# A change to a kernel

A Trainium2 kernel in raw Bass. Each change is traced through the code before it is run; then its result is given, and at the end why.

## The inputs

The reference program's inputs, by name, type and shape:

~~~text
x: float32 [8, 256, 512]
ctx_2048: float32 [8, 256, 512]
L0_xattn_Wq: float32 [512, 512]
L0_xattn_Wk: float32 [128, 512]
L0_xattn_Wv: float32 [128, 512]
L0_xattn_Wfc: float32 [512, 512]
L0_xattn_bfc: float32 [512]
L0_ffn_gate_weight: float32 [8, 512]
L0_ffn_gate_w: float32 [8, 352, 512]
L0_ffn_up_w: float32 [8, 352, 512]
L0_ffn_down_w: float32 [8, 512, 352]
L0_ffn_sh_gate_w: float32 [704, 512]
L0_ffn_sh_up_w: float32 [704, 512]
L0_ffn_sh_down_w: float32 [512, 704]
~~~

## The kernel

This version passes the check below. Parts that the changes do not touch are left out, as marked.

~~~python
from contextlib import ExitStack
import concourse.bass as bass
from concourse import mybir
F32 = mybir.dt.float32
BF16 = mybir.dt.bfloat16
I32 = mybir.dt.int32
ALU = mybir.AluOpType
ACT = mybir.ActivationFunctionType
AX = mybir.AxisListType
P = 128
D = 512
KD = D // P
BATCH, SEQ = 8, 256
T = BATCH * SEQ
TILES = T // P
HEADS, GROUPS, HD = 32, 8, 16
HPG = HEADS // GROUPS
SCALE = HD ** -0.5
EPS = 1e-5
NE, F = 8, 352
SH = 2
FT = [(0, 128), (128, 128), (256, 96)]
GU_W = KD * 2 * F
DN_W = len(FT) * D
SLOTS = 2 * T // P + NE - 1
BLOCKS, BT = 4, 512
TPB = BT // P
KQ = 1 + KD
PARTS_Q = (0, 0, 1, 1, 0, 2)
PARTS_K = (0, 1, 0, 1, 2, 0)
STACK = len(PARTS_Q) * HD
ROWS = STACK + 3
UH = HEADS // 2
UG = UH // HPG
UNITS = 2 * BATCH
FILLS = 4
VW = 32
EARLY = TILES // 2
PA, PB, PC = SH * EARLY, SLOTS, SH * (TILES - EARLY)
def build(nc, x, ctxT, wqT, wkvT, wfcT, bfc, gwT, wgu, wdn, wdt, out):
    def dram(name, shape, dt=F32):
        return nc.dram_tensor(name, shape, dt, kind="Internal").ap()
    q_parts = dram("q_parts", (3, D, T), BF16)
    k_parts = dram("k_parts", (3, P, T), BF16)
    v_dram = dram("v_dram", (TILES, P, GROUPS * VW))
    v_blocks = v_dram.rearrange("(n a) p c -> n p a c", a=TPB)
    neg_max = dram("neg_max", (UNITS, 3, 2 * UH, P), BF16)
    attn_dram = dram("attn_dram", (BATCH, 2, P, D))
    x2_dram = dram("x2_dram", (TILES, P, D))
    xn2_dram = dram("xn2_dram", (TILES, P, D))
# ... lines 51 to 58 left out
    with ExitStack() as ctx:
        def sb(name, shape, dt=F32):
            return ctx.enter_context(nc.sbuf_tensor("sb_" + name, shape, dt))
        def sem(name):
            return ctx.enter_context(nc.semaphore(name))
        bank = [ctx.enter_context(nc.psum_tensor(f"bank{i}", [P, 512], F32)) for i in range(8)]
# ... lines 65 to 68 left out
        def words(at, n):
            return weights[:, at:at + n]
        q_words, k_words, v_words, p_words = UH * SEQ // 2, UG * SEQ // 2, 2 * UG * VW, 2 * HPG * SEQ
        at = 0
# ... lines 73 to 81 left out
        at = 0
# ... lines 83 to 89 left out
        at = p2_end
# ... lines 91 to 94 left out
        parts = [words(at + s * 768, 768).bitcast(BF16).rearrange("p (s t) -> p s t", s=3) for s in range(2)]
# ... lines 96 to 101 left out
        at = SHGU0 - (KD * D + 4 * D + D)
# ... lines 103 to 114 left out
        def row(i):
            return rows[:, i * D:(i + 1) * D]
# ... lines 117 to 170 left out
        pstep = sem("pstep")
        pool_passed, dve_passed = sem("pool_passed"), sem("dve_passed")
# ... lines 173 to 176 left out
        kq_ready, v_ready, v_free = sem("kq_ready"), sem("v_ready"), sem("v_free")
        part1, rest_done, part3 = sem("part1"), sem("rest_done"), sem("part3")
        parts_st = [sem(f"parts_st{s}") for s in range(2)]
        v_st_dma = [sem(f"v_st_dma{s}") for s in range(2)]
        st_ld = [sem(f"st_ld{s}") for s in range(4)]
        kones = sem("kones")
# ... lines 183 to 189 left out
        attn_st = [sem(f"attn_st{s}") for s in range(2)]
# ... lines 191 to 195 left out
        x2_stored = [sem(f"x2_stored{s}") for s in range(2)]
        xn2_stored = [sem(f"xn2_stored{s}") for s in range(2)]
        lnt_stored = [sem(f"lnt_stored{s}") for s in range(2)]
# ... lines 199 to 209 left out
        y_st = [sem(f"y_st{s}") for s in range(2)]
# ... lines 211 to 216 left out
        GU_BANKS = [(0, 1), (2, 3)]
        Y_BANKS = [4, 5]
        HT_BANK, XT_BANK = 6, 7
        block = ctx.enter_context(nc.Block())
        @block.sync
        def _(sp):
            def load_block(n):
                s = n % 2
                if n >= 2:
                    sp.wait_ge(v_ready, n - 1)
                sp.dma_start(cxT[s], ctxT[n]).then_inc(c_ld[s], 16)
                if n >= 2:
                    sp.wait_ge(xT_ready, TPB * (n - 1))
                sp.dma_start(x_in[s], x_blocks[n]).then_inc(x_ld[s], 16)
            sp.dma_start(wkv_sb, wkvT).then_inc(w_kv, 16)
            load_block(0)
            sp.dma_start(wq_sb, wqT).then_inc(w_q, 16)
            load_block(1)
            load_block(2)
            load_block(3)
            for s in range(2):
                sp.wait_ge(parts_st[s], 16 * BLOCKS * KQ // 2)
                sp.wait_ge(v_st_dma[s], 16 * BLOCKS // 2)
            sp.wait_ge(kq_ready, KQ * BLOCKS)
            def load_unit(b, half, s):
                for i in range(len(PARTS_Q)):
                    sp.dma_start(
                        q_st[s][HD * i:HD * (i + 1)],
                        q_parts[PARTS_Q[i], half * UH * HD:(half + 1) * UH * HD, bass.ds(b * SEQ, SEQ)]
                        .rearrange("(h d) t -> d h t", d=HD)).then_inc(st_ld[s], 16)
                    sp.dma_start(
                        k_st[s][HD * i:HD * (i + 1)],
                        k_parts[PARTS_K[i], half * UG * HD:(half + 1) * UG * HD, bass.ds(b * SEQ, SEQ)]
                        .rearrange("(g d) t -> d g t", d=HD)).then_inc(st_ld[s], 16)
                for kt in range(2):
                    sp.dma_start(v_st[s][:, kt, :, :].rearrange("p g c -> p (g c)"),
                                 v_dram[bass.ds(b * 2 + kt, 1), :, half * UG * VW:(half + 1) * UG * VW]
                                 .rearrange("o p c -> (o p) c")).then_inc(st_ld[s], 16)
            def neg_max_rows(v, s, par, n):
                sp.wait_ge(nm_out[par], 16 * (n + 1))
                sp.dma_start(q_st[s][STACK:ROWS].rearrange("p h t -> p (h t)"),
                             neg_max[bass.ds(v, 1)].rearrange("o s r c -> (o s) (r c)")).then_inc(nm_in[s], 16)
            def store_attn(u, b, half, n):
                sp.wait_ge(attn_done, UG * (u + 1))
                sp.dma_start(attn_dram[bass.ds(b, 1), :, :, half * UG * HPG * HD:(half + 1) * UG * HPG * HD]
                             .rearrange("o q p c -> p (o q) c"), attn_u[half]).then_inc(attn_st[half], 16)
            for u in range(4):
                load_unit(u // 2, u % 2, u % 4)
# ... lines 265 to 274 left out
            with sp.Fori(0, 3) as i:
                sp.dma_start(slot_x_tiles[bass.ds(i * (SLOTS // 3), SLOTS // 3)].rearrange("t p d -> p t d"),
                             zero_row[:].unsqueeze(1).broadcast_to([P, SLOTS // 3, D])).then_inc(zeroed, 16)
                for r in range(4):
                    u = i * 4 + (1 + r)
# ... lines 280 to 282 left out
                    neg_max_rows(i * 4 + (3 + r), (3 + r) % 4, (3 + r) % 2, i * 2 + (3 + r) // 2)
            for u in range(12, 16):
                store_attn(u, u // 2, u % 2, None)
                if u == 12:
                    neg_max_rows(15, 3, 1, 7)
            for s in range(2):
                sp.wait_ge(attn_st[s], 16 * BATCH)
            def load_attn(b, s):
                sp.dma_start(a_in[s], attn_dram[bass.ds(b, 1), s].rearrange("o p d -> (o p) d")).then_inc(a_ld[s], 16)
            def load_res_rows(b, s):
                sp.dma_start(res_in[s], x_tiles[bass.ds(b * 2 + s, 1)].rearrange("o p d -> (o p) d")).then_inc(r_ld[s], 16)
            def load_gate_up(e, s):
                half = GU_W // 2
                sp.dma_start(weights[:, bass.ds(e * GU_W + (GU0 + s * half), half)],
                             wgu[bass.ds(e, 1), :, s * half:(s + 1) * half].rearrange("o p n -> (o p) n")
                             ).then_inc(w_routed, 16)
            def tile_of(dram_tiles, t):
                return dram_tiles[bass.ds(t, 1)].rearrange("o p d -> (o p) d")
            def store_lnT(t, s):
                sp.wait_ge(lnt_evac, t + 1)
                sp.dma_start(tile_of(xnT_dram, t), lnT[s]).then_inc(lnt_stored[s], 16)
            def store_x2(t, s):
                sp.wait_ge(x2_done, t + 1)
                sp.dma_start(tile_of(x2_dram, t), x2_sb[s]).then_inc(x2_stored[s], 16)
            def store_xn2(t, s):
                sp.wait_ge(ln2_done, t + 1)
                sp.dma_start(tile_of(xn2_dram, t), xn2_sb[s]).then_inc(xn2_stored[s], 16)
            for s in range(2):
                load_attn(0, s)
# ... lines 312 to 321 left out
            def token_tile(i, s, more=True):
                if more:
                    sp.wait_ge(ota_ready, i * 2 + (s + 2))
                    load_attn(i + (1 + s), 1 - s)
                store_lnT(i * 2 + s - 2, s)
                store_x2(i * 2 + s, s)
                load_res_rows(i + 1, s)
                load_gate_up(i, s)
                store_xn2(i * 2 + s, s)
            LAST_PAIR = TILES // 2 - 2
# ... lines 332 to 338 left out
                store_x2(t, t % 2)
                load_gate_up(NE - 1, t % 2)
                store_xn2(t, t % 2)
            for t in range(TILES - 2, TILES):
                store_lnT(t, t % 2)
            for s in range(2):
                sp.wait_ge(lnt_stored[s], 16 * TILES // 2)
                sp.wait_ge(x2_stored[s], 16 * TILES // 2)
                sp.wait_ge(xn2_stored[s], 16 * TILES // 2)
            def load_shared(t, s):
                sp.dma_start(xT[s], tile_of(xnT_dram, t)).then_inc(sx_ld[s], 16)
                sp.dma_start(tok_in[s], tile_of(x2_dram, t)).then_inc(x2_ld[s], 16)
            def store_base(t, s):
                sp.wait_ge(y_evac, t + 1)
                sp.dma_start(tile_of(x2_dram, t), tok_in[s]).then_inc(base_st[s], 16)
            def load_scatter(t):
                s = t % 2
                if t == 0:
                    sp.wait_ge(slots_done, 1)
                if t >= 2:
                    sp.wait_ge(sc_st[s], 32 * (t // 2))
                sp.dma_start(mid[s], xn2_dram[t]).then_inc(sc_ld[s], 16)
            def load_down(e):
                dn = DN0 + e * DN_W
                sp.dma_start(words(dn, 2 * D), wdn[e]).then_inc(w_routed, 16)
                sp.dma_start(words(dn + 2 * D, D)[0:FT[2][1]], wdt[e]).then_inc(w_routed, 16)
            def load_slots(n, s):
                sp.dma_start(tok_in[s], tile_of(slot_x_tiles, n)).then_inc(slot_ld[s], 16)
# ... lines 367 to 381 left out
            def store_slots(n, s):
                sp.wait_ge(y_evac, YB0 + 1 + n)
                sp.dma_start(tile_of(slot_y_tiles, n), mid[s]).then_inc(y_st[s], 16)
            sp.wait_ge(base_st[1], 16 * EARLY // 2)
            load_slots(1, 1)
# ... lines 387 to 395 left out
            def load_late(m, s):
                sp.dma_start(xT[s], tile_of(xnT_dram, m + EARLY)).then_inc(sx_ld[s], 16)
            def load_res(t, s):
                sp.dma_start(tok_in[s], tile_of(x2_dram, t)).then_inc(cx2_ld[s], 16)
            def store_out(t, q, s):
                sp.wait_ge(out_done, q + 1)
                sp.dma_start(tile_of(out_tiles, t), late[s]).then_inc(out_st[s], 16)
# ... lines 403 to 423 left out
        def _(pool):
            def select(out_, pattern, op, base_, mult_):
                nc.gpsimd.affine_select(out=out_, in_=out_, compare_op=op, fill=0.0, base=base_,
                                        pattern=pattern, channel_multiplier=mult_).then_inc(pstep, 1)
            nc.gpsimd.memset(zero_row[:], 0.0).then_inc(consts, 1)
            for s in range(2):
                nc.gpsimd.memset(v_blk[s], 0.0)
            nc.gpsimd.memset(ident[:], 1.0)
            nc.gpsimd.memset(tri[:], 1.0)
            nc.gpsimd.memset(lower[:], 1.0)
            nc.gpsimd.memset(ones[:], 1.0).then_inc(pstep, 1)
            pool.wait_ge(pstep, 1)
            for s in range(2):
                nc.gpsimd.memset(v_blk[s][:, :, :, HD:HD + 1], 1.0).then_inc(pstep, 1)
            select(ident[:], [[-1, P]], ALU.is_equal, 0, 1)
            select(tri[:], [[1, P]], ALU.is_gt, 0, -1)
            select(lower[:], [[1, NE], [-1, NE]], ALU.is_gt, 0, 0)
            nc.gpsimd.iota(iota_f[:], [[1, SLOTS + 1]], base=0, channel_multiplier=0,
                           allow_small_or_imprecise_dtypes=True).then_inc(pstep, 1)
            pool.wait_ge(pstep, 7)
            nc.gpsimd.engine_nop().then_inc(consts, 1)
            def cut(n, i, s, l):
                par = (KQ * s + l) % 2
                pool.wait_ge(rest_done, KQ * n + (KQ + l + 1))
                pool.sem_inc(pool_passed, 1)
                nc.gpsimd.tensor_copy(parts[par][:, 1, :], rest[par]).then_inc(pstep, 1)
                pool.wait_ge(pstep, KQ * n + (7 + l + 1))
                nc.gpsimd.tensor_tensor(parts[par][:, 2, :], rest[par], parts[par][:, 1, :],
                                        ALU.subtract).then_inc(part3, 1)
                pool.wait_ge(part3, KQ * n + (l + 1))
                pool.sem_inc(pool_passed, 1)
                dst = k_parts if l == 0 else q_parts[:, (l - 1) * P:l * P]
                nc.gpsimd.dma_start(dst[:, :, bass.ds(n * BT, BT)].rearrange("s p t -> p s t"),
                                    parts[par]).then_inc(parts_st[par], 16)
            with pool.Fori(0, BLOCKS // 2) as i:
                for s in range(2):
                    for l in range(KQ):
                        cut(i * 2 + s, i, s, l)
            pool.wait_ge(kq_ready, KQ * BLOCKS)
            for s in range(4):
                nc.gpsimd.memset(k_st[s][STACK:ROWS], 1.0).then_inc(kones, 1)
            pstep0 = 7 + KQ * BLOCKS
            def cut_max(v, par):
                pool.wait_ge(nm_rest_done, v + 1)
                pool.sem_inc(pool_passed, 1)
                nc.gpsimd.tensor_copy(nm[par][:, 1, :], nm_rest[par]).then_inc(pstep, 1)
                pool.wait_ge(pstep, v + (pstep0 + 1))
                nc.gpsimd.tensor_tensor(nm[par][:, 2, :], nm_rest[par], nm[par][:, 1, :],
                                        ALU.subtract).then_inc(nm_done, 1)
                pool.wait_ge(nm_done, v + 1)
                pool.sem_inc(pool_passed, 1)
                nc.gpsimd.dma_start(neg_max[bass.ds(v, 1)].rearrange("o s r c -> r (o s) c"),
                                    nm[par]).then_inc(nm_out[par], 16)
            with pool.Fori(0, UNITS // 2) as i:
                for s in range(2):
                    cut_max(i * 2 + s, s)
            pool.wait_ge(w_fc, 32)
            with pool.Fori(0, TILES // 2) as i:
                for s in range(2):
                    pool.wait_ge(r_ld[s], i * 16 + 16)
                    nc.gpsimd.tensor_tensor(res_in[s], res_in[s], bfc_sb, ALU.add).then_inc(xb_done, 1)
            pool.wait_ge(slots_done, 1)
            pool.wait_ge(zeroed, 3 * 16)
            for t in range(TILES):
                s = t % 2
                pool.wait_ge(sc_ld[s], 16 * (t // 2 + 1))
                for idx in (p1_i, p2_i):
                    nc.gpsimd.indirect_dma_start(
                        out=slot_x, out_offset=bass.IndirectOffsetOnAxis(ap=idx[:, t:t + 1], axis=0),
                        in_=mid[s], in_offset=None).then_inc(sc_st[s], 16)
            for s in range(2):
                pool.wait_ge(y_st[s], 16 * ((SLOTS + 1 - s) // 2))
            for q in range(2 * EARLY):
                s = q % 2
                t = q // 2 + s * EARLY
                if q >= 2:
                    pool.wait_ge(out_st[s], 16 * (q // 2))
                for buf, idx in ((mid[s], p1_i), (late[s], p2_i)):
                    nc.gpsimd.indirect_dma_start(
                        out=buf, out_offset=None, in_=slot_y,
                        in_offset=bass.IndirectOffsetOnAxis(ap=idx[:, t:t + 1], axis=0)).then_inc(gat_ld[s], 16)
        @block.scalar
        def _(act):
            act.wait_ge(consts, 2)
            def cut_first(n, i, s, l):
                par, uses = (KQ * s + l) % 2, (KQ * s + l) // 2
                act.wait_ge(kq_ready, KQ * n + (l + 1))
                act.wait_ge(parts_st[par], i * (16 * KQ) + 16 * uses)
                nc.scalar.copy(parts[par][:, 0, :], bank[l][:]).then_inc(part1, 1)
            with act.Fori(0, BLOCKS // 2) as i:
                for s in range(2):
                    n = i * 2 + s
                    act.wait_ge(var_done, n + 1)
                    nc.scalar.activation(std[:], var_e[:], ACT.Sqrt).then_inc(std_done, 1)
                    cut_first(n, i, s, 0)
                    act.wait_ge(v_ready, n + 1)
                    act.wait_ge(v_st_dma[s], i * 16)
                    nc.scalar.copy(v_blk[s][:, :, :, 0:HD],
                                   bank[5][:].rearrange("p (a g c) -> p a g c", a=TPB, g=GROUPS)).then_inc(v_free, 1)
                    for a in range(TPB):
                        act.wait_ge(xT_ready, n * TPB + (a + 1))
                        nc.scalar.copy(xnT[s][:, :, a * P:(a + 1) * P],
                                       bank[6 + a % 2][:].rearrange("p (k t) -> p k t", k=KD)).then_inc(xT_free, 1)
                    act.wait_ge(v_free, n + 2)
                    act.dma_start(v_blocks[bass.ds(n, 1)].rearrange("o p a c -> (o p) a c"),
                                  v_blk[s].rearrange("p a g c -> p a (g c)")).then_inc(v_st_dma[s], 16)
                    for l in range(1, KQ):
                        cut_first(n, i, s, l)
            def attn_act(G, fill_G=True, first=False, evac=True, par=0):
                if fill_G:
                    for f in range(FILLS):
                        kt, pair = f // 2, f % 2
                        act.wait_ge(st_ready, G * FILLS + (f + 1))
                        if f == 0 and not first:
                            act.wait_ge(pv_ready, G - 1)
                        nc.scalar.activation(probs[par][:, kt, pair * 512:(pair + 1) * 512], bank[2 + f][:], ACT.Exp,
                                             scale=SCALE).then_inc(exp_done, 1)
                if evac:
                    act.wait_ge(pv_ready, G)
                    if not first:
                        act.wait_ge(ot_ready, G - 2)
                    nc.scalar.copy(o_raw[1 - par], bank[6][:, 0:SEQ]).then_inc(pv_evac, 1)
            for G in range(UG):
                attn_act(G, first=(G < 3), evac=(G > 0), par=G % 2)
            with act.Fori(0, 3) as i:
                for r in range(4 * UG):
                    attn_act(i * (4 * UG) + (UG + r), par=r % 2)
            with act.Fori(0, 3) as i:
                for j in range(UG):
                    attn_act(i * UG + (13 * UG + j), par=j % 2)
            attn_act(UNITS * UG, fill_G=False, par=0)
            def ot_evac(t, s):
                act.wait_ge(ota_ready, t + 1)
                nc.scalar.copy(oT[s], bank[s][:].rearrange("p (k t) -> p k t", k=KD)).then_inc(ota_evac, 1)
            def lnt_out(t, s, stored):
                act.wait_ge(lnt_ready, t + 1)
                act.wait_ge(lnt_stored[s], stored * 16)
                nc.scalar.copy(lnT[s], bank[4 + s][:]).then_inc(lnt_evac, 1)
            def gate_out(t, s):
                act.wait_ge(gate_ready, t + 1)
                nc.scalar.copy(logits[:, bass.ds(t, 1), :], bank[6 + s][:, 0:NE].unsqueeze(1)).then_inc(gate_evac, 1)
            def std2(t):
                act.wait_ge(var2_done, t + 1)
                nc.scalar.activation(std[:, 0:1], var_e[:, 0:1], ACT.Sqrt).then_inc(std2_done, 1)
            ot_evac(0, 0)
            for t in range(2):
                ot_evac(t + 1, (t + 1) % 2)
                std2(t)
            with act.Fori(1, TILES // 2 - 1) as i:
                for s in range(2):
                    lnt_out(i * 2 + s - 2, s, i - 1)
# ... lines 575 to 583 left out
            for t in range(TILES - 2, TILES):
                lnt_out(t, t % 2, t // 2)
                gate_out(t, t % 2)
            act.wait_ge(soft_in, 1)
            nc.scalar.activation(score[:], score[:], ACT.Exp).then_inc(soft_exp, 1)
            def silu(w, par):
                act.wait_ge(g_ready, w + 1)
                if not (isinstance(w, int) and w < 2):
                    act.wait_ge(h_done, w - 1)
                nc.scalar.activation(sil[par][:], bank[GU_BANKS[par][0]][:, 0:F], ACT.Silu).then_inc(sil_done, 1)
            def ht_out(w, par):
                act.wait_ge(ht_ready, w + 1)
                if not (isinstance(w, int) and w < 2):
                    act.wait_ge(dn_done, w - 1)
                nc.scalar.copy(hT[par][:, 0:2, :], bank[HT_BANK][:, 0:2 * P].rearrange("p (j t) -> p j t", j=2))
                nc.scalar.copy(hT[par][0:FT[2][1], 2, :], bank[HT_BANK][0:FT[2][1], 2 * P:3 * P]).then_inc(ht_evac, 1)
# ... lines 600 to 604 left out
            TOTAL = PA + PB + PC
# ... lines 606 to 612 left out
        def _(pe):
            pe.wait_ge(consts, 2)
            pe.wait_ge(w_kv, 16)
            def project(l, n, lhs, rhs_):
                if not (isinstance(n, int) and n == 0):
                    pe.wait_ge(rest_done, n * KQ + (l + 1))
                for k in range(KD):
                    mm = nc.tensor.matmul(bank[l][:], lhs(k), rhs_[:, k, :], start=(k == 0), stop=(k == KD - 1))
                mm.then_inc(kq_ready, 1)
            with pe.Fori(0, BLOCKS // 2) as i:
                for s in range(2):
# ... lines 624 to 641 left out
                    for m in range(KD):
                        project(1 + m, n, lambda k: wq_sb[:, k, m * P:(m + 1) * P], xnT[s])
            pe.wait_ge(rest_done, KQ * (BLOCKS + 1))
            pe.wait_ge(xT_free, TILES + 2)
            pe.wait_ge(v_free, BLOCKS + 1)
            pe.wait_ge(kones, 4)
            def max_fill(v, s, j, f, first=False):
                qt, pair = f // 2, f % 2
                if not (first and j == 0 and f < 2):
                    pe.wait_ge(max_done, v * (FILLS * UG) + (FILLS * j + f - 1))
                for c in range(2):
                    mm = nc.tensor.matmul(bank[f % 2][:, c * SEQ:(c + 1) * SEQ],
                                          q_st[s][0:STACK, HPG * j + 2 * pair + c, qt * P:(qt + 1) * P],
                                          k_st[s][0:STACK, j, :], start=True, stop=True)
                mm.then_inc(max_ready, 1)
            def max_transpose(v, par, uses):
                pe.wait_ge(max_done, v * (FILLS * UG) + FILLS * UG)
                pe.wait_ge(ot_used, uses)
                nc.tensor.transpose(bank[7][0:2 * UH, 0:P], mx[par].rearrange("p h q -> p (h q)"),
                                    ident[:]).then_inc(mxt_ready, 1)
            def score_fill(G, s, j, f, first=False):
                kt, pair = f // 2, f % 2
                if not first:
                    pe.wait_ge(exp_done, G * FILLS + (f + 1 - FILLS))
                nc.tensor.matmul(bank[2 + f][:], k_st[s][0:ROWS, j, kt * P:(kt + 1) * P],
                                 q_st[s][0:ROWS, HPG * j + 2 * pair:HPG * j + 2 * pair + 2, :]
                                 .rearrange("p h t -> p (h t)"), start=True, stop=True).then_inc(st_ready, 1)
            def pv_part(G, s, j, f):
                kt = f // 2
                if f == 0:
                    pe.wait_ge(exp_done, G * FILLS + FILLS)
                    pe.wait_ge(pv_evac, G)
                for c in (2 * (f % 2), 2 * (f % 2) + 1):
                    mm = nc.tensor.matmul(bank[6][VW * c:VW * (c + 1), 0:SEQ], v_st[s][:, kt, j, :],
                                          probs[j % 2][:, kt, c * SEQ:(c + 1) * SEQ],
                                          start=(kt == 0), stop=(kt == 1), tile_position=(0, VW * c))
                if f == FILLS - 1:
                    mm.then_inc(pv_ready, 1)
            def attn_transpose(G, par, uses):
                pe.wait_ge(pv_evac, G + 1)
                pe.wait_ge(ot_used, uses)
                for qt in range(2):
                    tr = nc.tensor.transpose(bank[7][:, qt * P:(qt + 1) * P], o_raw[par][:, qt * P:(qt + 1) * P],
                                             ident[:])
                tr.then_inc(ot_ready, 1)
            def unit_ready(v, s, n):
                pe.wait_ge(st_ld[s], (n + 1) * (16 * (2 * len(PARTS_Q) + 2)))
            def attn_step(u, s, n, has_max=True, first=False, uses0=None):
# ... lines 690 to 694 left out
                for j in range(UG):
                    G = u * UG + j
# ... lines 697 to 721 left out
            LAST = UNITS * UG - 1
# ... lines 723 to 729 left out
            def ot_transpose(t, s, n):
                pe.wait_ge(a_ld[s], n * 16 + 16)
                if not (isinstance(t, int) and t < 2):
                    pe.wait_ge(ota_evac, t - 1)
                for k in range(KD):
                    tr = nc.tensor.transpose(bank[s][:, k * P:(k + 1) * P], a_in[s][:, k * P:(k + 1) * P], ident[:])
                tr.then_inc(ota_ready, 1)
            def out_project(t, s):
                pe.wait_ge(ota_evac, t + 1)
                if not (isinstance(t, int) and t < 2):
                    pe.wait_ge(x2_done, t - 1)
                for k in range(KD):
                    mm = nc.tensor.matmul(bank[2 + s][:], oT[s][:, k, :], wfc_sb[:, k, :],
                                          start=(k == 0), stop=(k == KD - 1))
                mm.then_inc(fc_ready, 1)
            def ln_transpose(t, s):
                pe.wait_ge(ln2_done, t + 1)
                if not (isinstance(t, int) and t < 2):
                    pe.wait_ge(lnt_evac, t - 1)
                for k in range(KD):
                    tr = nc.tensor.transpose(bank[4 + s][:, k * P:(k + 1) * P], xn2_sb[s][:, k * P:(k + 1) * P],
                                             ident[:])
                tr.then_inc(lnt_ready, 1)
            def gate(t, s):
                pe.wait_ge(lnt_evac, t + 1)
                if not (isinstance(t, int) and t < 2):
                    pe.wait_ge(gate_evac, t - 1)
                for k in range(KD):
                    mm = nc.tensor.matmul(bank[6 + s][:, 0:NE], lnT[s][:, k * P:(k + 1) * P], gw_sb[:, k, :],
                                          start=(k == 0), stop=(k == KD - 1))
                mm.then_inc(gate_ready, 1)
# ... lines 761 to 787 left out
            def gate_up(w, par, x_T, gu):
                if not (isinstance(w, int) and w < 2):
                    pe.wait_ge(h_done, w - 1)
                for which, ready in ((0, g_ready), (1, u_ready)):
                    for k in range(KD):
                        mm = nc.tensor.matmul(bank[GU_BANKS[par][which]][:, 0:F], x_T[:, k * P:(k + 1) * P],
                                              gu(k, which), start=(k == 0), stop=(k == KD - 1))
                    mm.then_inc(ready, 1)
# ... lines 796 to 808 left out
            def shared_gu(c):
                return lambda k, which: words(SHGU0 + c * GU_W + (2 * k + which) * F, F)
            def shared_dn(c):
                return lambda j, fs: words(SHDN0 + c * DN_W + j * D, D)[0:fs]
            def routed_gu(m):
                off = pe.value_load(gu_off[0:1, bass.ds(m, 1)], min_val=0, max_val=(NE - 1) * GU_W)
                return lambda k, which: weights[:, bass.ds(off + (GU0 + (2 * k + which) * F), F)]
            def routed_dn(m):
                off = pe.value_load(dn_off[0:1, bass.ds(m, 1)], min_val=0, max_val=(NE - 1) * DN_W)
                return lambda j, fs: weights[0:fs, bass.ds(off + (DN0 + j * D), D)]
            def early_up(t, s, n, c):
                if c == 0:
                    pe.wait_ge(sx_ld[s], n * 16 + 16)
                gate_up(t * 2 + c, c, xT[s], shared_gu(c))
            def early_down(t, s, c):
                down(t * 2 + c, c, t, s, shared_dn(c), begin=(c == 0), end=(c == 1))
# ... lines 825 to 843 left out
            def slot_transpose(m, s, n):
                pe.wait_ge(slot_ld[s], n * 16 + 16)
                if not (isinstance(m, int) and m == 0):
                    pe.wait_ge(xt_evac, m)
                for k in range(KD):
                    tr = nc.tensor.transpose(bank[XT_BANK][:, k * P:(k + 1) * P], tok_in[s][:, k * P:(k + 1) * P],
                                             ident[:])
                tr.then_inc(xt_ready, 1)
            def slot_up(m, s):
                pe.wait_ge(xt_evac, m + 1)
                gate_up(m + B0, s, xT[s], routed_gu(m))
            def slot_down(m, s):
                down(m + B0, s, m + YB0, (YB0 + s) % 2, routed_dn(m))
# ... lines 857 to 873 left out
            def late_up(m, s, n, c):
                if c == 0:
                    pe.wait_ge(sx_ld[s], n * 16 + (16 * EARLY // 2 + 16))
                gate_up(m * 2 + (C0 + c), (C0 + c) % 2, xT[s], shared_gu(c))
            def late_down(m, s, c):
                down(m * 2 + (C0 + c), (C0 + c) % 2, m + YC0, s, shared_dn(c), begin=(c == 0), end=(c == 1))
# ... lines 880 to 896 left out
        def _(dve):
            def chain(start):
                count = [0]
                def link(ins, relay=False):
                    count[0] += 1
                    ins.then_inc(step, 1)
                    dve.wait_ge(step, start + count[0])
                    if relay:
                        dve.sem_inc(dve_passed, 1)
                link.count = count
                return link
            def newton(link, n):
                v, sd, a, b, r = var_e[:, 0:n], std[:, 0:n], rs_a[:, 0:n], rs_b[:, 0:n], rstd[:, 0:n]
                link(nc.vector.reciprocal(a, sd))
                link(nc.vector.tensor_tensor(b, a, a, ALU.mult))
                link(nc.vector.tensor_tensor(b, b, v, ALU.mult))
                link(nc.vector.tensor_scalar(b, b, -0.5, 1.5, ALU.mult, ALU.add))
                link(nc.vector.tensor_tensor(r, a, b, ALU.mult))
            dve.sem_inc(xT_free, 2)
            dve.sem_inc(rest_done, KQ)
            dve.sem_inc(v_free, 1)
            LN_STEPS = 7
            with dve.Fori(0, BLOCKS // 2) as i:
                for s in range(2):
                    n = i * 2 + s
                    link = chain(n * LN_STEPS)
                    dve.wait_ge(x_ld[s], i * 16 + 16)
                    for a in range(TPB):
# ... lines 925 to 935 left out
                    for l in range(KQ):
                        par = (KQ * s + l) % 2
                        dve.wait_ge(part1, n * KQ + (l + 1))
                        nc.vector.tensor_tensor(rest[par], bank[l][:], parts[par][:, 0, :],
                                                ALU.subtract).then_inc(rest_done, 1)
            links = BLOCKS * LN_STEPS
            def reduce(v, par, j, f):
                qt, pair = f // 2, f % 2
                dve.wait_ge(max_ready, v * (FILLS * UG) + (FILLS * j + f + 1))
                nc.vector.tensor_reduce(mx[par][:, HPG * j + 2 * pair:HPG * j + 2 * pair + 2, qt:qt + 1],
                                        bank[f % 2][:].rearrange("p (c k) -> p c k", c=2), AX.X,
                                        ALU.max).then_inc(max_done, 1)
            def neg_max_part(v, par, n):
                dve.wait_ge(mxt_ready, v + 1)
                dve.wait_ge(nm_out[par], n * 16)
                nc.vector.tensor_scalar(nm[par][:, 0, :], bank[7][0:2 * UH, 0:P], -1.0, None,
                                        ALU.mult).then_inc(nm_first, 1)
                dve.wait_ge(nm_first, v + 1)
                nc.vector.scalar_tensor_tensor(nm_rest[par], bank[7][0:2 * UH, 0:P], -1.0, nm[par][:, 0, :],
                                               ALU.mult, ALU.subtract).then_inc(nm_rest_done, 1)
                dve.wait_ge(nm_rest_done, v + 1)
                dve.sem_inc(ot_used, 1)
            def normalise(G, half, b, j):
                dve.wait_ge(ot_ready, G + 1)
                if j == 0:
                    dve.wait_ge(attn_st[half], b * 16)
                src = bank[7][:, 0:2 * P].rearrange("p (q h c) -> p q h c", q=2, c=VW)
                nc.vector.reciprocal(o_rec, src[:, :, :, HD]).then_inc(rec_done, 1)
                dve.wait_ge(rec_done, G + 1)
                nc.vector.tensor_tensor(
                    attn_u[half][:, :, j * HPG * HD:(j + 1) * HPG * HD].rearrange("p q (h d) -> p q h d", d=HD),
                    src[:, :, :, 0:HD], o_rec.unsqueeze(3).broadcast_to([P, 2, HPG, HD]),
                    ALU.mult).then_inc(attn_done, 1)
                dve.wait_ge(attn_done, G + 1)
                dve.sem_inc(ot_used, 1)
            def attn_step(u, par, n, has_max=True, first=False):
                for j in range(UG):
                    for f in range(FILLS):
                        if has_max:
                            reduce(u + 2, par, j, f)
                    if not (first and j < 2):
                        if j < 2:
                            normalise(u * UG + (j - 2), 1 - par, n - 1 + par, j + 2)
                        else:
                            normalise(u * UG + (j - 2), par, n, j - 2)
                if has_max:
                    neg_max_part(u + 2, par, n + 1)
# ... lines 983 to 994 left out
            for G in (UNITS * UG - 2, UNITS * UG - 1):
                normalise(G, 1, 7, G % UG)
            def residual_norm(t, s, n):
                link = chain(t * 7 + links)
                dve.wait_ge(fc_ready, t + 1)
                dve.wait_ge(xb_done, t + 1)
                dve.wait_ge(x2_stored[s], n * 16)
                nc.vector.tensor_tensor(x2_sb[s], bank[2 + s][:], res_in[s], ALU.add).then_inc(x2_done, 1)
                dve.wait_ge(x2_done, t + 1)
                link(nc.vector.bn_stats(stats[:, 0, :], x2_sb[s]), relay=True)
                link(nc.vector.bn_aggr(mv[:, 0, :], stats[:, 0, :]))
                nc.vector.tensor_scalar(var_e[:, 0:1], mv[:, 0, 1:2], EPS, None, ALU.add).then_inc(var2_done, 1)
                dve.wait_ge(std2_done, t + 1)
                newton(link, 1)
                dve.wait_ge(xn2_stored[s], n * 16)
                nc.vector.tensor_scalar(xn2_sb[s], x2_sb[s], mv[:, 0, 0:1], rstd[:, 0:1],
                                        ALU.subtract, ALU.mult).then_inc(ln2_done, 1)
            with dve.Fori(0, TILES // 2) as i:
                for s in range(2):
                    residual_norm(i * 2 + s, s, i)
            link = route_link = chain(links + 7 * TILES)
            def bc(ap, axis, n):
                shape = list(ap.shape)
                return ap.unsqueeze(axis).broadcast_to(shape[:axis] + [n] + shape[axis:])
            def hidden(w, par):
                dve.wait_ge(u_ready, w + 1)
                dve.wait_ge(sil_done, w + 1)
                if not (isinstance(w, int) and w < 2):
                    dve.wait_ge(ht_ready, w - 1)
                nc.vector.tensor_tensor(h_sb[par][:], bank[GU_BANKS[par][1]][:, 0:F], sil[par][:],
                                        ALU.mult).then_inc(h_done, 1)
            def softmax():
                dve.wait_ge(gate_evac, TILES)
                link(nc.vector.tensor_reduce(t_tile[:, 0, :], logits[:], AX.X, ALU.max))
                nc.vector.tensor_tensor(score[:], logits[:], bc(t_tile[:, 0, :], 2, NE), ALU.subtract).then_inc(soft_in, 1)
                dve.wait_ge(soft_exp, 1)
                link(nc.vector.tensor_reduce(t_tile[:, 1, :], score[:], AX.X, ALU.add))
                link(nc.vector.reciprocal(t_tile[:, 2, :], t_tile[:, 1, :]))
                link(nc.vector.tensor_tensor(score[:], score[:], bc(t_tile[:, 2, :], 2, NE), ALU.mult))
            def rank(out_, val, n):
                before = cmp_a[:, 0:TILES * n * n].rearrange("p (t i j) -> p t i j", t=TILES, i=n)
                equal = cmp_b[:, 0:TILES * n * n].rearrange("p (t i j) -> p t i j", t=TILES, i=n)
                nc.vector.tensor_tensor(before, bc(val, 2, n), bc(val, 3, n), ALU.is_gt)
                link(nc.vector.tensor_tensor(equal, bc(val, 2, n), bc(val, 3, n), ALU.is_equal))
                left = lower[:, 0:n, 0:n]
                link(nc.vector.tensor_tensor(equal, equal, bc(left, 1, TILES), ALU.mult))
                link(nc.vector.tensor_tensor(before, before, equal, ALU.add))
                link(nc.vector.tensor_reduce(out_, before, AX.X, ALU.add))
            def choose():
                for s in range(2):
                    dve.wait_ge(xn2_stored[s], 16 * TILES // 2)
                    dve.wait_ge(lnt_stored[s], 16 * TILES // 2)
                link(nc.vector.tensor_reduce(gmax[:], score[:].rearrange("p t (g e) -> p t g e", e=2), AX.X, ALU.max))
                rank(grank[:], gmax[:], NE // 2)
                link(nc.vector.tensor_scalar(grank[:], grank[:], 2.0, None, ALU.is_lt))
                link(nc.vector.tensor_tensor(score[:].rearrange("p t (g e) -> p t g e", e=2),
                                             score[:].rearrange("p t (g e) -> p t g e", e=2),
                                             bc(grank[:], 3, 2), ALU.mult))
                rank(pos[:], score[:], NE)
                nc.vector.tensor_scalar(sel[:], pos[:], 2.0, None, ALU.is_lt).then_inc(sel_done, 1)
                dve.wait_ge(sel_done, 1)
                link(nc.vector.tensor_tensor(wsel[:], score[:], sel[:], ALU.mult))
# ... lines 1057 to 1099 left out
            def early_sum(t, s, n):
                dve.wait_ge(dn_done, t * 2 + 2)
                dve.wait_ge(x2_ld[s], n * 16 + 16)
                nc.vector.tensor_tensor(tok_in[s], bank[Y_BANKS[s]][:], tok_in[s], ALU.add).then_inc(y_evac, 1)
# ... lines 1104 to 1116 left out
            def slot_evac(m, s):
                dve.wait_ge(xt_ready, m + 1)
                dve.wait_ge(u_ready, m + (B0 - 1))
                nc.vector.tensor_copy(xT[s], bank[XT_BANK][:]).then_inc(xt_evac, 1)
            def slot_result(m, s, n):
                dve.wait_ge(dn_done, m + (B0 + 1))
                dve.wait_ge(y_st[s], n * 16)
                nc.vector.tensor_copy(mid[s], bank[Y_BANKS[(YB0 + s) % 2]][:]).then_inc(y_evac, 1)
            for s in range(2):
                dve.wait_ge(sc_st[s], 32 * TILES // 2)
            slot_evac(0, 0)
            hidden(B0, 0)
            early_sum(EARLY - 1, 1, EARLY // 2 - 1)
            slot_evac(1, 1)
            with dve.Fori(0, (SLOTS - 3) // 2) as i:
                for r in range(2):
                    m = i * 2 + (1 + r)
# ... lines 1134 to 1142 left out
            def early_out(m, base_):
                dve.wait_ge(cx2_ld[0], m * 16 + 16)
                dve.wait_ge(gat_ld[0], m * 32 + 32)
                dve_link = chain(base_)
                dve_link(nc.vector.scalar_tensor_tensor(tok_in[0], mid[0], w1[:, bass.ds(m, 1)], tok_in[0],
                                                        ALU.mult, ALU.add))
                nc.vector.scalar_tensor_tensor(late[0], late[0], w2[:, bass.ds(m, 1)], tok_in[0],
                                               ALU.mult, ALU.add).then_inc(out_done, 1)
            def late_out(m, ypar, base_):
                dve.wait_ge(cx2_ld[1], m * 16 + 16)
                dve.wait_ge(dn_done, m * 2 + (C0 + 2))
                nc.vector.tensor_tensor(tok_in[1], bank[Y_BANKS[ypar]][:], tok_in[1], ALU.add).then_inc(y_evac, 1)
                dve.wait_ge(y_evac, m + (YC0 + 1))
                dve.wait_ge(gat_ld[1], m * 32 + 32)
                dve_link = chain(base_)
                dve_link(nc.vector.scalar_tensor_tensor(tok_in[1], mid[1], w1[:, bass.ds(m + EARLY, 1)], tok_in[1],
                                                        ALU.mult, ALU.add))
                nc.vector.scalar_tensor_tensor(late[1], late[1], w2[:, bass.ds(m + EARLY, 1)], tok_in[1],
                                               ALU.mult, ALU.add).then_inc(out_done, 1)
# ... lines 1162 to 1181 left out
    def contraction_first(w):
        return np.ascontiguousarray(w.T.reshape(KD, P, -1).transpose(1, 0, 2))
# ... lines 1184 to 1197 left out
def kernel(x, ctx_2048, L0_xattn_Wq, L0_xattn_Wk, L0_xattn_Wv, L0_xattn_Wfc, L0_xattn_bfc, L0_ffn_gate_weight,
# ... lines 1199 to 1207 left out
    args = [nc.dram_tensor(k, v.shape, mybir.dt.from_np(v.dtype), kind="ExternalInput").ap() for k, v in arrays.items()]
    out = nc.dram_tensor("out", (T, D), F32, kind="ExternalOutput").ap()
# ... lines 1210 to 1213 left out
~~~

## The check

Each version is built for the chip and then run in the instruction-level simulator with its race detector on. The run must end, and the outputs must be finite and agree with the reference within bounds. A version can fail by a data race, a semaphore race, a deadlock, NaN or inf, wrong values, a read of memory that it has not written, or a refusal by the build. The simulator fills memory that was never written with NaN and refuses most reads of bytes that still belong to an earlier tile. The race detector takes semaphore waits and drains, with what follows from them, as order. Queue order serves between TensorE's matmuls and transposes, except in the row-tile case below; on another engine it does not order a compute instruction's write after an earlier compute instruction's read, whatever the distance. It also counts as data races, when nothing orders them, two engines on one PSUM bank and 32-partition quadrant, reads included; two matmuls from different row tiles of one tiling mode into one bank and quadrant; and two Pool instructions in which different Q7 cores both read or both write the same 16 partitions, the cores being counted from each operand's start partition. A wait on an engine's compute instruction covers its earlier compute instructions. Most reads of SBUF or PSUM bytes last written under another tensor's name are refused, padding included.

## Change 1, to the kernel above

~~~diff
--- before.py
+++ after.py
@@ -35,6 +35,7 @@
 UNITS = 2 * BATCH
 FILLS = 4
 VW = 32
+FREE = 16
 EARLY = TILES // 2
 PA, PB, PC = SH * EARLY, SLOTS, SH * (TILES - EARLY)
 def build(nc, x, ctxT, wqT, wkvT, wfcT, bfc, gwT, wgu, wdn, wdt, out):
@@ -232,11 +233,20 @@
             load_block(0)
             sp.dma_start(wq_sb, wqT).then_inc(w_q, 16)
             load_block(1)
-            load_block(2)
-            load_block(3)
+            def store_parts(n, l):
+                sp.wait_ge(part3, KQ * n + l + 1)
+                dst = k_parts if l == 0 else q_parts[:, (l - 1) * P:l * P]
+                par = (KQ * n + l) % 2
+                sp.dma_start(dst[:, :, n * BT:(n + 1) * BT].rearrange("s p t -> p s t"),
+                             parts[par]).then_inc(parts_st[par], 16)
+            for n in range(BLOCKS):
+                if n + 2 < BLOCKS:
+                    load_block(n + 2)
+                for l in range(KQ):
+                    store_parts(n, l)
             for s in range(2):
-                sp.wait_ge(parts_st[s], 16 * BLOCKS * KQ // 2)
-                sp.wait_ge(v_st_dma[s], 16 * BLOCKS // 2)
+                sp.wait_ge(parts_st[s], FREE + 16 * BLOCKS * KQ // 2)
+                sp.wait_ge(v_st_dma[s], FREE + 16 * BLOCKS // 2)
             sp.wait_ge(kq_ready, KQ * BLOCKS)
             def load_unit(b, half, s):
                 for i in range(len(PARTS_Q)):
@@ -286,7 +296,7 @@
                 if u == 12:
                     neg_max_rows(15, 3, 1, 7)
             for s in range(2):
-                sp.wait_ge(attn_st[s], 16 * BATCH)
+                sp.wait_ge(attn_st[s], FREE + 16 * BATCH)
             def load_attn(b, s):
                 sp.dma_start(a_in[s], attn_dram[bass.ds(b, 1), s].rearrange("o p d -> (o p) d")).then_inc(a_ld[s], 16)
             def load_res_rows(b, s):
@@ -342,9 +352,9 @@
             for t in range(TILES - 2, TILES):
                 store_lnT(t, t % 2)
             for s in range(2):
-                sp.wait_ge(lnt_stored[s], 16 * TILES // 2)
-                sp.wait_ge(x2_stored[s], 16 * TILES // 2)
-                sp.wait_ge(xn2_stored[s], 16 * TILES // 2)
+                sp.wait_ge(lnt_stored[s], FREE + 16 * TILES // 2)
+                sp.wait_ge(x2_stored[s], FREE + 16 * TILES // 2)
+                sp.wait_ge(xn2_stored[s], FREE + 16 * TILES // 2)
             def load_shared(t, s):
                 sp.dma_start(xT[s], tile_of(xnT_dram, t)).then_inc(sx_ld[s], 16)
                 sp.dma_start(tok_in[s], tile_of(x2_dram, t)).then_inc(x2_ld[s], 16)
@@ -450,16 +460,11 @@
                 pool.wait_ge(pstep, KQ * n + (7 + l + 1))
                 nc.gpsimd.tensor_tensor(parts[par][:, 2, :], rest[par], parts[par][:, 1, :],
                                         ALU.subtract).then_inc(part3, 1)
-                pool.wait_ge(part3, KQ * n + (l + 1))
-                pool.sem_inc(pool_passed, 1)
-                dst = k_parts if l == 0 else q_parts[:, (l - 1) * P:l * P]
-                nc.gpsimd.dma_start(dst[:, :, bass.ds(n * BT, BT)].rearrange("s p t -> p s t"),
-                                    parts[par]).then_inc(parts_st[par], 16)
             with pool.Fori(0, BLOCKS // 2) as i:
                 for s in range(2):
                     for l in range(KQ):
                         cut(i * 2 + s, i, s, l)
-            pool.wait_ge(kq_ready, KQ * BLOCKS)
+            pool.wait_ge(part3, KQ * BLOCKS)
             for s in range(4):
                 nc.gpsimd.memset(k_st[s][STACK:ROWS], 1.0).then_inc(kones, 1)
             pstep0 = 7 + KQ * BLOCKS
@@ -492,7 +497,7 @@
                         out=slot_x, out_offset=bass.IndirectOffsetOnAxis(ap=idx[:, t:t + 1], axis=0),
                         in_=mid[s], in_offset=None).then_inc(sc_st[s], 16)
             for s in range(2):
-                pool.wait_ge(y_st[s], 16 * ((SLOTS + 1 - s) // 2))
+                pool.wait_ge(y_st[s], FREE + 16 * ((SLOTS + 1 - s) // 2))
             for q in range(2 * EARLY):
                 s = q % 2
                 t = q // 2 + s * EARLY
@@ -504,11 +509,13 @@
                         in_offset=bass.IndirectOffsetOnAxis(ap=idx[:, t:t + 1], axis=0)).then_inc(gat_ld[s], 16)
         @block.scalar
         def _(act):
+            for stored in parts_st + v_st_dma + lnt_stored:
+                act.sem_inc(stored, FREE)
             act.wait_ge(consts, 2)
             def cut_first(n, i, s, l):
                 par, uses = (KQ * s + l) % 2, (KQ * s + l) // 2
                 act.wait_ge(kq_ready, KQ * n + (l + 1))
-                act.wait_ge(parts_st[par], i * (16 * KQ) + 16 * uses)
+                act.wait_ge(parts_st[par], i * (16 * KQ) + (FREE + 16 * uses))
                 nc.scalar.copy(parts[par][:, 0, :], bank[l][:]).then_inc(part1, 1)
             with act.Fori(0, BLOCKS // 2) as i:
                 for s in range(2):
@@ -517,7 +524,7 @@
                     nc.scalar.activation(std[:], var_e[:], ACT.Sqrt).then_inc(std_done, 1)
                     cut_first(n, i, s, 0)
                     act.wait_ge(v_ready, n + 1)
-                    act.wait_ge(v_st_dma[s], i * 16)
+                    act.wait_ge(v_st_dma[s], i * 16 + FREE)
                     nc.scalar.copy(v_blk[s][:, :, :, 0:HD],
                                    bank[5][:].rearrange("p (a g c) -> p a g c", a=TPB, g=GROUPS)).then_inc(v_free, 1)
                     for a in range(TPB):
@@ -557,7 +564,7 @@
                 nc.scalar.copy(oT[s], bank[s][:].rearrange("p (k t) -> p k t", k=KD)).then_inc(ota_evac, 1)
             def lnt_out(t, s, stored):
                 act.wait_ge(lnt_ready, t + 1)
-                act.wait_ge(lnt_stored[s], stored * 16)
+                act.wait_ge(lnt_stored[s], stored * 16 + FREE)
                 nc.scalar.copy(lnT[s], bank[4 + s][:]).then_inc(lnt_evac, 1)
             def gate_out(t, s):
                 act.wait_ge(gate_ready, t + 1)
@@ -915,6 +922,8 @@
             dve.sem_inc(xT_free, 2)
             dve.sem_inc(rest_done, KQ)
             dve.sem_inc(v_free, 1)
+            for stored in attn_st + x2_stored + xn2_stored + y_st:
+                dve.sem_inc(stored, FREE)
             LN_STEPS = 7
             with dve.Fori(0, BLOCKS // 2) as i:
                 for s in range(2):
@@ -958,7 +967,7 @@
             def normalise(G, half, b, j):
                 dve.wait_ge(ot_ready, G + 1)
                 if j == 0:
-                    dve.wait_ge(attn_st[half], b * 16)
+                    dve.wait_ge(attn_st[half], b * 16 + FREE)
                 src = bank[7][:, 0:2 * P].rearrange("p (q h c) -> p q h c", q=2, c=VW)
                 nc.vector.reciprocal(o_rec, src[:, :, :, HD]).then_inc(rec_done, 1)
                 dve.wait_ge(rec_done, G + 1)
@@ -998,7 +1007,7 @@
                 link = chain(t * 7 + links)
                 dve.wait_ge(fc_ready, t + 1)
                 dve.wait_ge(xb_done, t + 1)
-                dve.wait_ge(x2_stored[s], n * 16)
+                dve.wait_ge(x2_stored[s], n * 16 + FREE)
                 nc.vector.tensor_tensor(x2_sb[s], bank[2 + s][:], res_in[s], ALU.add).then_inc(x2_done, 1)
                 dve.wait_ge(x2_done, t + 1)
                 link(nc.vector.bn_stats(stats[:, 0, :], x2_sb[s]), relay=True)
@@ -1006,7 +1015,7 @@
                 nc.vector.tensor_scalar(var_e[:, 0:1], mv[:, 0, 1:2], EPS, None, ALU.add).then_inc(var2_done, 1)
                 dve.wait_ge(std2_done, t + 1)
                 newton(link, 1)
-                dve.wait_ge(xn2_stored[s], n * 16)
+                dve.wait_ge(xn2_stored[s], n * 16 + FREE)
                 nc.vector.tensor_scalar(xn2_sb[s], x2_sb[s], mv[:, 0, 0:1], rstd[:, 0:1],
                                         ALU.subtract, ALU.mult).then_inc(ln2_done, 1)
             with dve.Fori(0, TILES // 2) as i:
@@ -1042,8 +1051,8 @@
                 link(nc.vector.tensor_reduce(out_, before, AX.X, ALU.add))
             def choose():
                 for s in range(2):
-                    dve.wait_ge(xn2_stored[s], 16 * TILES // 2)
-                    dve.wait_ge(lnt_stored[s], 16 * TILES // 2)
+                    dve.wait_ge(xn2_stored[s], FREE + 16 * TILES // 2)
+                    dve.wait_ge(lnt_stored[s], FREE + 16 * TILES // 2)
                 link(nc.vector.tensor_reduce(gmax[:], score[:].rearrange("p t (g e) -> p t g e", e=2), AX.X, ALU.max))
                 rank(grank[:], gmax[:], NE // 2)
                 link(nc.vector.tensor_scalar(grank[:], grank[:], 2.0, None, ALU.is_lt))
@@ -1120,7 +1129,7 @@
                 nc.vector.tensor_copy(xT[s], bank[XT_BANK][:]).then_inc(xt_evac, 1)
             def slot_result(m, s, n):
                 dve.wait_ge(dn_done, m + (B0 + 1))
-                dve.wait_ge(y_st[s], n * 16)
+                dve.wait_ge(y_st[s], n * 16 + FREE)
                 nc.vector.tensor_copy(mid[s], bank[Y_BANKS[(YB0 + s) % 2]][:]).then_inc(y_evac, 1)
             for s in range(2):
                 dve.wait_ge(sc_st[s], 32 * TILES // 2)
~~~

### Trace

1. The diff, in order.
 - `FREE = 16` is new.
 - SP: `load_block(2)` and `load_block(3)` move into `for n in range(BLOCKS)`, and `store_parts` is added. This touches `parts`, `part3`, `parts_st`, `k_parts` and `q_parts`. The closing waits on `parts_st` and `v_st_dma` gain FREE.
 - SP: the final waits on `attn_st`, `lnt_stored`, `x2_stored` and `xn2_stored` gain FREE.
 - Pool: `cut` loses its `part3` wait, one `pool_passed` increment and the DMA. The wait before the `k_st` memsets changes from `kq_ready` to `part3`. The `y_st` waits gain FREE.
 - ACT: `sem_inc(stored, FREE)` covers `parts_st`, `v_st_dma` and `lnt_stored`, and the matching waits rise.
 - DVE: `sem_inc(stored, FREE)` covers `attn_st`, `x2_stored`, `xn2_stored` and `y_st`, and the matching waits rise, those in `choose` included.

2. Are the new store's slots and addresses the old ones? The old parity is `(KQ * s + l) % 2`, the new one `(KQ * n + l) % 2`. With n = 2i+s the difference is 10i, which is even. At n=0 the slots are 0,1,0,1,0; at n=1 they are 1,0,1,0,1; at n=3, l=4 the index is 19, slot 1, as before. The destination `n * BT:(n + 1) * BT` ends at 2048 = T. For l=4 the q rows are 384..511. Source and destination are both BF16, so no cast is asked of an SP DMA; the Trainium skill's DMA page ties cast and accumulate to GpSimd, and neither occurs. The operand is legal.

3. Does the SP store see all three parts? It waits `part3 >= KQ*n+l+1`. Pool increments `part3` on the subtraction into `[:, 2, :]`, after `wait_ge(pstep, KQ * n + (7 + l + 1))` for the copy into `[:, 1, :]`. Before that copy Pool waits on `rest_done` KQ*n+KQ+l+1, where the first 5 are the primer. That DVE subtraction waited on `part1`, the ACT copy into `[:, 0, :]`. For n=0, l=0 the values are part1 1, rest_done 6, pstep 8, part3 1. All three writes are ordered.

4. Without its own `part3` wait, can Pool's next use of a slot overwrite what an earlier instruction still reads? Index 2 writes `parts[0][:, 1, :]`, which the subtraction of index 0 read. Queue order alone does not cover that. Index 2's copy waits on rest_done 8; DVE waited on part1 3; ACT waited on `parts_st[0] >= 16+16*1 = 32`; that needs store 0 complete, and SP issued it after part3 1. The chain closes the write, and the rewriting of `rest[0]` by DVE as well. The `pstep` wait between copy and subtraction also remains in place.

5. ACT's thresholds. Index 0: 16, met by ACT's own increment. Index 1: 16. Index 2: 32. Index 4: 48. Index 5 (slot 1, uses 2): 48, stores 1 and 3. Index 6: 64, stores 0, 2, 4. Index 9: 16+64 = 80, four earlier slot-1 stores. For i=1 each adds 80, which is five stores per slot; index 19 needs 160, nine stores. The final total is 16+160 = 176, equal to SP's `FREE + 16 * BLOCKS * KQ // 2`. Each slot has at most one store in flight, because the next one depends on ACT's wait for the former. Partial completion counts of two DMAs cannot mix.

6. Can SP's new order lock up? At n=0 `load_block(2)` waits on v_ready 1 and xT_ready 4 ahead of store 0. ACT first stalls on a store at index 2. Before that, in `cut_first(n, i, s, 0)`, the v copy, four xT copies and index 1, it needs no store. Block 1 was loaded ahead of the loop. SP then issues stores 0..4. `load_block(3)` waits on v_ready 2 and xT_ready 8. Block 1's ACT work up to that point includes index 5 (needs stores 1 and 3); index 6, behind the xT copies, needs 0, 2, 4; all are issued already. Index 7 is the first to need store 5, and by then ACT has handled all of block 1's v and xT data. DVE reaches block 1's normalisation after the five block-0 subtractions, which need only block-0 stores.

7. PE in block 1 needs rest_done 6..10 for its banks, which block 0 provides. The exact v and transpose order on PE is in left-out lines; the printed ACT order places those results before the q copies. At n=2 and n=3 no loads precede the stores, and blocks 2 and 3 are already requested. No cycle is visible.

8. Did the `k_st` memset lose an order by dropping `kq_ready`? `k_st` may overlay first-phase buffers; the exact layout is left out. Pool's last cut waited on rest_done 15+5+5 = 25, hence part1 20, and ACT's 20th copy waited on kq_ready 20. The old order therefore follows. `part3 >= 20` additionally covers Pool's final reads of `rest`, which the removed per-cut wait gave. The last stores of `parts` were not awaited there in the old code either, and `parts` begins past `at = p2_end`. Partitions 96:99 do not meet the `q_st`/`k_st` loads at 0:96.

9. Removed `pool_passed` increment: does anything wait on it? No printed wait names that semaphore, and `pstep` keeps its count, so `pstep0 = 27` still holds. A wait in a left-out line cannot be decided.

10. Can the primer be mistaken for a DMA increment? For `parts_st`, `v_st_dma` and `lnt_stored`, ACT primes first, and every DMA on them follows an ACT copy through `part1`, `v_free` or `lnt_evac`. For the DVE group every store follows `attn_done`, `x2_done`, `ln2_done` or `y_evac`. The primer thus precedes each DMA increment, and ACT's and DVE's first waits at 16 can only be met by it.

11. Totals: `attn_st` 16+128 for 8 stores per half. The `*_stored` semaphores 16+128 for 8 tiles per slot, the same in `choose`. `y_st` with SLOTS 39: 16+320 and 16+304. `v_st_dma` 16+32. Loop waits: x2 and xn2 for n=7 need 128, seven stores. `lnt_out` for tiles 14 and 15 has stored 7, giving 128. Each equals the old threshold plus 16.

12. The Trainium skill's DMA page advises a dedicated semaphore that is 0 at first DMA use, and waits in multiples of 16. Here it is 16 at first use. All thresholds stay multiples of 16, and the completion accounting that page describes is additive, so full increments still mean landed data. A builder refusal over this remains a small risk. Engine `sem_inc` above 1 already appears as `dve.sem_inc(rest_done, KQ)`.

13. Weighing: the riskiest new access is SP's read of `parts[par]` against ACT's next overwrite, closed by `act.wait_ge(parts_st[par], i * (16 * KQ) + (FREE + 16 * uses))`. The SP order shows no cycle, and the primer is ordered before every DMA increment. The remaining doubt is hidden users of the primed semaphores or of `pool_passed`. The forecast is a pass.

Verdict before the run: it passes the check (chance of passing: 82 in 100).

### Result

The version passed the check.

## Why change 1 passed

A near version failed with a data race:

~~~text
RaceCondition: Serialization hazard (Pool instruction with Q7 core 6 writing SBUF partitions 96-111 then Pool instruction with Q7 core 0 writing SBUF partitions 96-111): the earlier instruction is Pool instruction #59 and engine Pool is only synchronized with Pool instructions through #58 when the current instruction issues; two Q7 cores both reading, or both writing, the same 16 SBUF partitions at the same time can corrupt data and hang the Pool engine (seen on trn2 hardware). Make the Pool engine wait for the earlier instruction's completion before it issues the current one.
Earlier instruction:
[cut]
~~~

From that version to this one:

~~~diff
--- before.py
+++ after.py
@@ -465,5 +465,5 @@
                     for l in range(KQ):
                         cut(i * 2 + s, i, s, l)
-            pool.wait_ge(kq_ready, KQ * BLOCKS)
+            pool.wait_ge(part3, KQ * BLOCKS)
             for s in range(4):
                 nc.gpsimd.memset(k_st[s][STACK:ROWS], 1.0).then_inc(kones, 1)
~~~

The easiest place to break is on Pool, between the last `cut` and `nc.gpsimd.memset(k_st[s][STACK:ROWS], 1.0)`. `STACK` is 6 * 16 = 96, so the memset starts at partition 96 and Q7 core 0 writes there. The subtraction in `cut` covers all partitions from 0, so core 6 writes 96-111. The tensors need not overlap. The deciding rule comes from the message: two cores must not write the same 16 partitions at once, and Pool must wait for the earlier instruction. The Trainium skill's GPSIMD page agrees that consecutive Pool instructions are no barrier between cores.

Before the change, `pool.wait_ge(part3, KQ * n + (l + 1))` closed every cut, the last at 20. The change removes it with the DMA. `pool.wait_ge(part3, KQ * BLOCKS)` restores the order, since 5 * 4 = 20 is reached only when the last subtraction completes. The near version differs only in waiting on `kq_ready`, which counts TensorE projections and says nothing of that subtraction's completion. Its message gives Pool instruction #59 as the earlier instruction, likely the last cut's subtraction, with cores 6 and 0 on 96-111. The later one is likely the first memset. Between cuts the hazard does not arise, because the printed operands all take the full partition range.

On a chip. No chip run of this version is shown, and a pass in the simulator leaves that open.

The trace in hindsight. The forecast was right. Step 8 was the deciding one: it saw that `part3 >= 20` replaces what "the removed per-cut wait gave", but valued it only for reads of `rest` and never asked which Q7 cores write partitions 96-111. Step 13 accordingly named another access, SP's read of `parts[par]`, as the riskiest. Not one step is false. The pass settles for the simulator the doubts over a semaphore holding 16 at first DMA use (step 12), over `pool_passed` (step 9) and over the SP order (steps 6 and 7). Steps 7, 8 and 9 leaned partly on left-out lines.

To carry over. When a wait is removed from a Pool loop along with a DMA, check the next Pool instruction whose operand starts at another partition: where different Q7 cores would then both read or both write the same 16 partitions, it needs a wait or an explicit drain that covers the earlier Pool instruction's completion, even where the tensors are disjoint.
